# Two-step top-p graph attention layer followed by a top-two expert layer

A Trainium2 kernel in raw Bass, and a series of changes to it. Each change is traced through the code, then its result is given.

The kernel runs `STEPS = 2` attention steps over 1354 rows held as `T = 11` tiles: the tensor engine forms logits, the scalar engine exponentiates them into `probs`, and the vector engine finds a cut per row that keeps the top-p mass. Transposed probability tiles then multiply the node features, and the scalar engine copies each result out of PSUM banks 6 and 7, scaled by `rkept`. A router picks two of 64 experts per row; rounds of `CAP = 96` slots send rows through DRAM, and experts run in four groups of 16. Two sets of three PSUM banks (`SETS`) are reused across phases. Every order between engines comes from explicit semaphore counts, several of which start with a raised value that marks double buffers as free.

## The inputs

The reference program's inputs, by name, type and shape:

~~~text
x: float32 [1354, 128]
adj: float32 [1354, 1354]
L0_gnn_W1: float32 [64, 128]
L0_gnn_W2: float32 [64, 64]
L0_gnn_W3: float32 [64, 128]
L0_gnn_U1: float32 [2, 128, 128]
L0_gnn_U2: float32 [2, 128, 128]
L0_gnn_ln_g: float32 [128]
L0_gnn_ln_b: float32 [128]
L0_ffn_Wr: float32 [128, 64]
L0_ffn_br: float32 [64]
L0_ffn_W1: float32 [64, 128, 256]
L0_ffn_b1: float32 [64, 256]
L0_ffn_W2: float32 [64, 256, 128]
L0_ffn_b2: float32 [64, 128]
~~~

## The kernel

This version passes the check below. Parts that the changes do not touch are left out, as marked.

~~~python
import math
from contextlib import ExitStack
import concourse.bass as bass
from concourse import mybir
P = 128
N = 1354
D = 128
DA = 64
STEPS = 2
TOP_P = 0.9
EPS = 1e-5
T = -(-N // P)
NP = T * P
LAST = N - (T - 1) * P
E = 64
F = 256
FC = F // P
CAP = 96
ROUNDS = -(-N // CAP)
SLOTS = 16
GROUPS = E // SLOTS
WIDTH = (113, 25)
CHUNKS = tuple(N // w for w in WIDTH)
RANGE = math.log2(2 * N / (1.0 - TOP_P)) + 0.1
STEPS_OF_CUT = (6, 10)
RETRY = 6
PARTS = ((0, 6), (6, T))
EXACT = 32
FAR = float(E * CAP * 2)
def build(nc, x, adj_t, w1_t, w2_t, w3_t, u_t, ln_g, ln_b, wr, br, ew1, eb1, ew2, eb2, consts, out):
    BF16 = mybir.dt.bfloat16
    F32, I32, U32 = mybir.dt.float32, mybir.dt.int32, mybir.dt.uint32
    ALU = mybir.AluOpType
    ACT = mybir.ActivationFunctionType
    AX = mybir.AxisListType
    slot_x = nc.dram_tensor("slot_x", [E * CAP, D], F32, kind="Internal").ap()
    slot_y = nc.dram_tensor("slot_y", [E * CAP, D], F32, kind="Internal").ap()
    with ExitStack() as ctx:
        def sb(name, shape, dt=F32):
            return ctx.enter_context(nc.sbuf_tensor(name, shape, dt))
        def sem(name):
            return ctx.enter_context(nc.semaphore(name))
        adj = sb("adj", [P, T, NP])
        probs = sb("probs", [P, T, N])
        xraw = sb("xraw", [P, T, D])
        f0 = sb("f0", [P, T, D + 1])
        f1 = sb("f1", [P, T, D + 1])
        a1 = sb("a1", [P, T, D])
        t_a = sb("t_a", [P, NP])
        t_a2 = sb("t_a2", [P, NP])
        t_f1 = sb("t_f1", [P, NP])
        t_f2 = sb("t_f2", [P, NP])
        p_t = sb("p_t", [P, 2, T, P])
        q_t, k_t = (p_t[0:DA, b, :, :].rearrange("p t n -> p (t n)") for b in range(2))
        below = t_a2[:, 0:N]
        cand = sb("cand", [P, T, 8 * max(CHUNKS)])
        picked = below[:, 0:2 * 8 * max(CHUNKS)].rearrange("p (b c) -> p b c", b=2)
        column = t_f2[:, 0:N // 2].bitcast(mybir.dt.int16)
        raised = t_f2[:, N // 2:N].bitcast(BF16)
        most_tiles = max(b - a for a, b in PARTS)
        junk = t_a2[:, :].bitcast(BF16)[:, 0:most_tiles * 8 * max(CHUNKS)].rearrange("p (t c) -> p t c", t=most_tiles)
        w1s = sb("w1s", [D, DA])
        w2s = sb("w2s", [DA, DA])
# ... lines 64 to 79 left out
        zsum = sb("zsum", [P, T])
        target = sb("target", [P, T])
        lo = sb("lo", [P, T])
        hi = sb("hi", [P, T])
        mid = sb("mid", [P, T])
        mass = sb("mass", [P, T])
        above = sb("above", [P, T])
        found = sb("found", [P, T])
        hidden = sb("hidden", [P, T])
        one_i = sb("one_i", [P, T], I32)
        last7 = sb("last7", [P, T, 7])
        place = sb("place", [P, T, 8], U32)
        retop = sb("retop", [P, 1, 8])
        redone = sb("redone", [P, 1, 8])
        both = sb("both", [P, 2, T])
        both_i = sb("both_i", [1, 2, T], I32)
        some_i = sb("some_i", [1, 2], I32)
        some = sb("some", [1, 2])
        flags, ties = both[:, 0, :], both[:, 1, :]
# ... lines 99 to 120 left out
        def region(n):
            nonlocal at
            at += n
            return flat_s[:, at - n:at]
# ... lines 125 to 148 left out
        def small(*shape, dt=F32):
            nonlocal used
            size = math.prod(shape)
            used += size
            piece = flat_c[:, used - size:used]
            piece = piece if dt is F32 else piece.bitcast(dt)
            return piece if len(shape) == 1 else piece.rearrange("p (a b) -> p a b", a=shape[0])
# ... lines 156 to 163 left out
        slot_i = small(2, T, dt=I32)
        gate = small(2, T)
        gdiff = small(T)
        gexp = small(T)
        most = small(1)
        most_i = small(1, dt=I32)
        psum = ctx.enter_context(nc.psum_tensor("psum", [P, 8, 512], F32))
        flat = psum[:, :, :].rearrange("p b n -> p (b n)")
        SETS = [flat[:, 0:1536], flat[:, 1536:3072]]
        counts = SETS[1][0:1, NP:NP + 2 * T].rearrange("p (k t) -> p k t", k=2)
        s_x, s_adj, s_w, s_xr = sem("x_loaded"), sem("adj_loaded"), sem("weights_loaded"), sem("x_reloaded")
        s_zero, s_zeroed = sem("zero_tile_ready"), sem("slots_zeroed")
        s_col = sem("column_numbers_ready")
        s_flag, s_flagsum = sem("flags_ready"), sem("flags_summed")
        s_var, s_std = sem("variance_ready"), sem("std_ready")
        s_norm = sem("rows_normalised")
        s_tp, s_te = sem("transposes_done"), sem("transposes_copied")
        s_proj, s_projc = sem("projections_done"), sem("projections_copied")
        s_lg = [sem(f"logits_ready{n}") for n in range(STEPS)]
# ... lines 183 to 196 left out
        s_m, s_rk, s_rkc = sem("choices_ready"), sem("ranks_ready"), sem("ranks_read")
        s_cb, s_cbt, s_cbtc, s_b2 = sem("combine_ready"), sem("combine_transposed"), sem("combine_copied"), sem("bias_ready")
        s_most = sem("largest_count_ready")
        s_slot, s_sent = sem("slots_ready"), sem("tokens_sent")
        s_xg = sem("tokens_loaded")
        s_wl = [sem(f"expert_weights{s}") for s in range(SLOTS)]
        s_pass = sem("wait_passed")
        s_xt, s_xtf = sem("tokens_transposed"), sem("transpose_banks_freed")
        s_hp, s_hf = sem("hidden_ready"), sem("hidden_banks_freed")
        s_hd = sem("second_hidden_banks_freed")
        s_y, s_yf = sem("expert_out_ready"), sem("out_banks_freed")
        s_ys, s_yg = sem("expert_out_stored"), sem("outputs_gathered")
        s_acc, s_out = sem("result_ready"), sem("result_stored")
        block = ctx.enter_context(nc.Block())
        chunks = [(0, 512), (512, 512), (1024, N - 1024)]
        wide = [(0, 512), (512, 512), (1024, NP - 1024)]
        def rows(c):
            return P if c < T - 1 else LAST
        def hidden_bank(s, c):
            return psum[:, (2, 6)[s % 2] + c, 0:CAP]
        def held(eng, semaphore, value):
            eng.wait_ge(semaphore, value)
            eng.sem_inc(s_pass, 1)
        def each_round(eng, body):
            body(0)
            eng.wait_ge(s_most, 1)
            largest = eng.value_load(most_i[0:1, 0:1], min_val=0, max_val=N)
            with eng.Fori(1, ROUNDS) as r:
                with eng.If(largest > r * CAP):
                    body(r)
        @block.sync
        def _(sp):
# ... lines 229 to 241 left out
            def body(r):
                def group(g):
                    for s in range(SLOTS):
                        e = g * SLOTS + s
                        sp.wait_ge(s_y, r * E + e + 1)
                        sp.dma_start(rw1[:, s, :], ew1[bass.ds(e * D, D), :]).then_inc(s_wl[s], 16)
                        sp.dma_start(rw2[:, s, :, :], ew2[bass.ds(e * F, F), :].rearrange("(c p) d -> p c d", p=P)).then_inc(s_wl[s], 16)
                with sp.Fori(0, GROUPS) as g:
                    group(g)
            each_round(sp, body)
            sp.wait_ge(s_acc, 1)
            sp.dma_start(out[0:(T - 1) * P, :].rearrange("(t p) d -> p t d", p=P), acc[:, 0:T - 1, :]).then_inc(s_out, 16)
            sp.dma_start(out[(T - 1) * P:N, :], acc[0:LAST, T - 1, :]).then_inc(s_out, 16)
            sp.wait_ge(s_out, 32)
        @block.gpsimd
        def _(gp):
            nc.gpsimd.memset(zero, 0.0).then_inc(s_zero, 1)
            gp.iota(column, pattern=[[1, N]], base=0, channel_multiplier=0, allow_small_or_imprecise_dtypes=True).then_inc(s_col, 1)
            gp.wait_ge(s_zeroed, 16)
            def body(r):
                held(gp, s_slot, r + 1)
                for k in range(2):
                    for i in range(T):
                        gp.indirect_dma_start(out=slot_x, out_offset=bass.IndirectOffsetOnAxis(ap=slot_i[:, k, i:i + 1], axis=0),
                                              in_=xn[:, i, :], in_offset=None, bounds_check=E * CAP - 1, oob_is_err=False).then_inc(s_sent, 16)
                held(gp, s_sent, (r + 1) * (2 * T * 16))
                for q in range(GROUPS):
                    gp.dma_start(xg[:, q * SLOTS:(q + 1) * SLOTS, :],
                                 slot_x[q * SLOTS * CAP:(q + 1) * SLOTS * CAP, :].rearrange("(e c) d -> c e d", c=CAP)).then_inc(s_xg, 16)
                held(gp, s_ys, (r + 1) * (GROUPS * 16) + 16)
                for k in range(2):
                    for i in range(T):
                        gp.indirect_dma_start(out=yg[:, k, i, :], out_offset=None, in_=slot_y,
                                              in_offset=bass.IndirectOffsetOnAxis(ap=slot_i[:, k, i:i + 1], axis=0),
                                              bounds_check=E * CAP - 1, oob_is_err=False).then_inc(s_yg, 16)
            each_round(gp, body)
        @block.tensor
        def _(pe):
            def transposes(src, which, width=D):
                for i in range(T):
                    last = nc.tensor.transpose(SETS[which][0:width, i * P:(i + 1) * P], src[:, i, 0:width], ident)
                last.then_inc(s_tp, 1)
            pe.wait_ge(s_w, 16 * 7)
            pe.wait_ge(s_norm, 1)
            transposes(f0, 0)
            for n in range(STEPS):
                ta = t_a
                pe.wait_ge(s_te, 1 if n == 0 else 3)
                for c0, w in wide:
                    last = nc.tensor.matmul(SETS[1][0:DA, c0:c0 + w], w1s[:, :], ta[:, c0:c0 + w], start=True, stop=True)
                last.then_inc(s_proj, 1)
                for c0, w in wide:
                    last = nc.tensor.matmul(SETS[0][0:DA, c0:c0 + w], w3s[:, :], ta[:, c0:c0 + w], start=True, stop=True)
                last.then_inc(s_proj, 1)
                pe.wait_ge(s_projc, 3 * n + 1)
                for c0, w in wide:
                    last = nc.tensor.matmul(SETS[1][0:DA, c0:c0 + w], w2s[:, :], t_a2[0:DA, c0:c0 + w], start=True, stop=True)
                last.then_inc(s_proj, 1)
                pe.wait_ge(s_projc, 3 * n + 3)
                for i in range(T):
                    if i >= 2:
                        pe.wait_ge(s_exp[n], i - 1)
                    for c0, w in chunks:
                        last = nc.tensor.matmul(SETS[i % 2][:, c0:c0 + w], q_t[:, i * P:(i + 1) * P], k_t[:, c0:c0 + w], start=True, stop=True)
                    last.then_inc(s_lg[n], 1)
                pe.wait_ge(s_adj, 32)
                if n == 1:
                    pe.wait_ge(s_rs[0], 1)
                fin = f0 if n == 0 else f1
                for i in range(T):
# ... lines 312 to 314 left out
                    for c in range(T):
                        nc.tensor.matmul(ob, adj[0:rows(c), c, i * P:(i + 1) * P], fin[0:rows(c), c, 0:D + 1], start=(c == 0), stop=False)
                    nc.tensor.matmul(ob, ident, fin[:, i, 0:D + 1], start=False, stop=True).then_inc(s_r[n], 1)
                pe.wait_ge(s_rc[n], T)
                pe.wait_ge(s_exp[n], T)
                vin = f0 if n == 0 else a1
                for i in range(T + 1):
                    for part, (a, b) in enumerate(PARTS):
                        if i == a:
                            pe.wait_ge(s_flag, n * len(PARTS) + part + 1)
                            if a > 0:
                                pe.wait_ge(s_ptc[n], a)
                            for k in range(2):
                                last = nc.tensor.matmul(counts[:, k, a:b], ones[:, 0:1], both[:, k, a:b], start=True, stop=True)
                            last.then_inc(s_flagsum, 1)
                    if i < T:
                        pe.wait_ge(s_mask[n], i + 1)
                        if i >= 2:
                            pe.wait_ge(s_ptc[n], i - 1)
                        for c in range(T):
                            last = nc.tensor.transpose(SETS[i % 2][0:rows(c), c * P:(c + 1) * P], probs[:, i, c * P:c * P + rows(c)], ident)
                        last.then_inc(s_pt[n], 1)
                    if i >= 1:
                        j = i - 1
                        pe.wait_ge(s_ptc[n], j + 1)
                        if j >= 2:
                            pe.wait_ge(s_ac[n], j - 1)
                        for c in range(T):
                            last = nc.tensor.matmul(psum[:, 6 + j % 2, 0:D], p_t[0:rows(c), j % 2, c, :], vin[0:rows(c), c, 0:D], start=(c == 0), stop=(c == T - 1))
                        last.then_inc(s_a[n], 1)
                pe.wait_ge(s_ac[n], T)
                pe.wait_ge(s_rs[n], 1)
# ... lines 347 to 350 left out
                else:
                    transposes(f1, 1)
                    transposes(xraw, 0)
                    pe.wait_ge(s_te, 5)
            nc.tensor.drain().then_inc(s_y, SLOTS)
            for i in range(T):
                if i >= 2:
                    pe.wait_ge(s_hc, i - 1)
                ob = psum[:, 6 + i % 2, 0:D]
                for u, src in enumerate((t_f1, t_f2, t_a, t_a2)):
                    nc.tensor.matmul(ob, src[:, i * P:(i + 1) * P], us[:, u, :], start=(u == 0), stop=False)
                nc.tensor.matmul(ob, ident, f0[:, i, 0:D], start=False, stop=True).then_inc(s_h, 1)
            pe.wait_ge(s_norm, 2)
            transposes(xn, 0)
            pe.wait_ge(s_te, 6)
            for i in range(T):
                last = nc.tensor.matmul(SETS[1][:, i * E:(i + 1) * E], t_a[:, i * P:(i + 1) * P], wrs[:, :], start=True, stop=True, skip_group_check=True)
            last.then_inc(s_rl, 1)
            pe.wait_ge(s_m, 1)
            for i in range(T):
                ob = SETS[0][:, i * E:(i + 1) * E]
                nc.tensor.matmul(ob, tri, mm[:, i, :], start=True, stop=(i == 0))
                if i > 0:
                    nc.tensor.matmul(ob, ones, macc[:, i - 1, :], start=False, stop=True)
            nc.tensor.matmul(SETS[0][:, T * E:(T + 1) * E], ones, macc[:, T - 1, :], start=True, stop=True).then_inc(s_rk, 1)
            pe.wait_ge(s_cb, 1)
            pe.wait_ge(s_rlc, 1)
            for i in range(T):
                last = nc.tensor.transpose(SETS[1][0:E, i * P:(i + 1) * P], comb[:, i, :], ident)
            last.then_inc(s_cbt, 1)
            pe.wait_ge(s_cbtc, 1)
            pe.wait_ge(s_rkc, 1)
            for i in range(T):
                last = nc.tensor.matmul(SETS[0][:, i * D:(i + 1) * D], comb_t[:, i * P:(i + 1) * P], eb2s, start=True, stop=True)
            last.then_inc(s_b2, 1)
            def body(r):
                held(pe, s_xg, (r + 1) * (GROUPS * 16))
                for b in range(E // 4):
                    pe.wait_ge(s_xtf, r * (E // 4) + b + 1)
                    for k in range(4):
                        last = nc.tensor.transpose(psum[:, b % 2, k * CAP:(k + 1) * CAP], xg[:, 4 * b + k, :], ident[0:CAP, 0:CAP])
                    last.then_inc(s_xt, 1)
                held(pe, s_xtf, (r + 1) * (E // 4) + 2)
                def group(g):
                    for s in range(SLOTS + 1):
                        if s < SLOTS:
                            e = g * SLOTS + s
                            held(pe, s_wl[s], 32 * (r * GROUPS + g + 1))
                            pe.wait_ge(s_hf, r * E + e + 1)
                            pe.wait_ge(s_hd, r * E + e + 1)
                            for c in range(FC):
                                last = nc.tensor.matmul(hidden_bank(s, c), rw1[:, s, c * P:(c + 1) * P],
                                                        xgt[:, bass.ds(e, 1), :], start=True, stop=True)
                            last.then_inc(s_hp, 1)
                        if s >= 1:
                            e = g * SLOTS + s - 1
                            pe.wait_ge(s_hf, r * E + e + 3)
                            pe.wait_ge(s_hd, r * E + e + 3)
                            pe.wait_ge(s_yf, r * E + e + 1)
                            for c in range(FC):
                                last = nc.tensor.matmul(psum[0:CAP, 4 + (s - 1) % 2, 0:D], hid[:, (s - 1) % 2, c, 0:CAP], rw2[:, s - 1, c, :],
                                                        start=(c == 0), stop=(c == FC - 1))
                            last.then_inc(s_y, 1)
                with pe.Fori(0, GROUPS) as g:
                    group(g)
            each_round(pe, body)
        @block.scalar
        def _(act):
            def std(k):
                act.wait_ge(s_var, k)
                nc.scalar.activation(rstd[:, :], rstd[:, :], ACT.Sqrt).then_inc(s_std, 1)
            def copy_out(dst, which, k, width=D):
                act.wait_ge(s_tp, k)
                nc.scalar.activation(dst[0:width, :], SETS[which][0:width, 0:NP], ACT.Copy).then_inc(s_te, 1)
            std(1)
            copy_out(t_a, 0, 1)
            for n in range(STEPS):
                tmid = t_a2[0:DA, :]
                for k, (dst, which) in enumerate(((tmid, 1), (k_t[:, :], 0), (q_t[:, :], 1))):
                    act.wait_ge(s_proj, 3 * n + k + 1)
                    nc.scalar.activation(dst, SETS[which][0:DA, 0:NP], ACT.Copy).then_inc(s_projc, 1)
                if n == 0:
                    act.wait_ge(s_zeroed, 16)
                for i in range(T):
                    act.wait_ge(s_neg[n], i + 1)
                    nc.scalar.activation(probs[:, i, :], SETS[i % 2][:, 0:N], ACT.Exp, bias=negmax[:, i:i + 1],
                                         accum_out=zsum[:, i:i + 1])
                    nc.scalar.activation(cand[:, i, 0:8 * CHUNKS[n]], cand[:, i, 0:8 * CHUNKS[n]], ACT.Exp, bias=negmax[:, i:i + 1]).then_inc(s_exp[n], 1)
                rdst = f1 if n == 0 else xraw
                for i in range(T):
                    act.wait_ge(s_r[n], i + 1)
                    if n == 0:
                        nc.scalar.activation(rrow[:, i:i + 1], psum[:, 6 + i % 2, D:D + 1], ACT.Copy)
                    nc.scalar.activation(rdst[:, i, 0:D], psum[:, 6 + i % 2, 0:D], ACT.Copy).then_inc(s_rc[n], 1)
                adst = a1 if n == 0 else f1
                for i in range(T + 1):
                    if i < T:
                        act.wait_ge(s_pt[n], i + 1)
                        if i >= 2:
                            act.wait_ge(s_a[n], i - 1)
                        pt = p_t[:, i % 2, :, :].rearrange("p t n -> p (t n)")
                        nc.scalar.activation(pt[:, 0:NP - P], SETS[i % 2][:, 0:NP - P], ACT.Copy)
                        nc.scalar.activation(pt[0:LAST, NP - P:NP], SETS[i % 2][0:LAST, NP - P:NP], ACT.Copy).then_inc(s_ptc[n], 1)
                    if i >= 1:
                        j = i - 1
                        act.wait_ge(s_a[n], j + 1)
                        act.wait_ge(s_scale[n], j + 1)
                        nc.scalar.activation(adst[:, j, 0:D], psum[:, 6 + j % 2, 0:D], ACT.Copy, scale=rkept[:, j:j + 1]).then_inc(s_ac[n], 1)
                if n == 0:
                    copy_out(t_f1, 0, 2)
                    copy_out(t_a, 1, 3)
                else:
                    copy_out(t_a2, 1, 4)
                    copy_out(t_f2, 0, 5)
            for i in range(T):
                act.wait_ge(s_h, i + 1)
                nc.scalar.activation(hrow[:, i, :], psum[:, 6 + i % 2, 0:D], ACT.Copy).then_inc(s_hc, 1)
            std(2)
            std(3)
            copy_out(t_a, 0, 6)
            act.wait_ge(s_gd, 1)
            nc.scalar.activation(gexp, gdiff, ACT.Exp).then_inc(s_ge, 1)
            act.wait_ge(s_cbt, 1)
            nc.scalar.activation(comb_t[:, :], SETS[1][0:E, 0:NP], ACT.Copy).then_inc(s_cbtc, 1)
            nc.scalar.drain().then_inc(s_hf, 2)
            nc.scalar.drain().then_inc(s_ys, 16)
            def body(r):
                def group(g):
                    for s in range(SLOTS):
                        e = g * SLOTS + s
                        act.wait_ge(s_hp, r * E + e + 1)
                        if s >= 2:
                            act.wait_ge(s_y, SLOTS + r * E + e - 1)
                        nc.scalar.activation(hid[:, s % 2, 0, 0:CAP], hidden_bank(s, 0), ACT.Relu,
                                             bias=eb1s[:, bass.ds(e * FC, 1)]).then_inc(s_hf, 1)
                    act.wait_ge(s_yf, r * E + g * SLOTS + SLOTS + 2)
                    act.dma_start(slot_y[bass.ds(g * (SLOTS * CAP), SLOTS * CAP), :].rearrange("(e c) d -> c e d", c=CAP), ysb[0:CAP, :, :]).then_inc(s_ys, 16)
                with act.Fori(0, GROUPS) as g:
                    group(g)
            each_round(act, body)
        @block.vector
        def _(dve):
            V = nc.vector
            def settle():
                V.drain()
            def variance(src, k):
                for i in range(T):
                    V.bn_stats(stats[:, i, :], src(i))
                settle()
                for i in range(T):
                    V.bn_aggr(mv[:, i, :], stats[:, i, :])
                settle()
                V.tensor_scalar(rstd[:, :], mv[:, :, 1], EPS, None, ALU.add).then_inc(s_var, 1)
                dve.wait_ge(s_std, k)
                V.reciprocal(rstd[:, :], rstd[:, :])
                settle()
            def normalise(src, dst, k):
                variance(src, k)
                for i in range(T):
                    V.tensor_scalar(dst(i), src(i), mv[:, i, 0:1], rstd[:, i:i + 1], ALU.subtract, ALU.mult)
                settle()
# ... lines 512 to 514 left out
            V.memset(f1[:, :, D:D + 1], 1.0)
            V.drain().then_inc(s_norm, 1)
            def cumulate(a, b, eight):
                for j in range(8):
                    V.tensor_tensor(cum[:, a:b, j + 1], cum[:, a:b, j], eight[:, :, j], ALU.add)
                    settle()
            def update(a, b):
                V.tensor_tensor(yes[:, a:b], mass[:, a:b], target[:, a:b], ALU.is_lt)
                V.tensor_tensor(no[:, a:b], mass[:, a:b], target[:, a:b], ALU.is_ge)
                settle()
                V.copy_predicated(hi[:, a:b], yes[:, a:b], mid[:, a:b])
                V.copy_predicated(above[:, a:b], yes[:, a:b], mass[:, a:b])
                V.copy_predicated(lo[:, a:b], no[:, a:b], mid[:, a:b])
                settle()
            def row_mass(i):
                V.scalar_tensor_tensor(out=below[:, :], in0=probs[:, i, :], scalar=mid[:, i:i + 1], in1=probs[:, i, :],
                                       op0=ALU.is_ge, op1=ALU.mult, accum_out=mass[:, i:i + 1])
                settle()
            def halve_row(i):
                lo_i, hi_i, mid_i = (a[:, i:i + 1].bitcast(I32) for a in (lo, hi, mid))
                V.tensor_tensor(low_i[:, i:i + 1], lo_i, hi_i, ALU.bitwise_xor)
                V.tensor_tensor(high_i[:, i:i + 1], lo_i, hi_i, ALU.bitwise_and)
                settle()
                V.tensor_scalar(low_i[:, i:i + 1], low_i[:, i:i + 1], 1, None, ALU.arith_shift_right)
                settle()
                V.tensor_tensor(mid_i, low_i[:, i:i + 1], high_i[:, i:i + 1], ALU.add)
                settle()
                row_mass(i)
                update(i, i + 1)
# ... lines 544 to 560 left out
            def any_flag(flags, a, b):
                V.tensor_reduce(flag32[:, 0:1], flags[:, a:b], axis=AX.X, op=ALU.max)
                settle()
                V.transpose(flag32t[:, :], flag32[:, :])
                settle()
                V.tensor_reduce(flag1[:, :], flag32t[:, :], axis=AX.X, op=ALU.max)
                settle()
                V.tensor_copy(flag_i[:, :], flag1[:, :])
                settle()
                four = [dve.value_load(flag_i[q:q + 1, 0:1], min_val=0, max_val=2) for q in range(0, P, 32)]
                return four[0] + four[1] + four[2] + four[3]
# ... lines 572 to 626 left out
            V.memset(flag32[:, :], 0.0)
            V.memset(one_i[:, :], 1)
            dve.wait_ge(s_col, 1)
            for n in range(STEPS):
                width, chunk_count = WIDTH[n], CHUNKS[n]
                cands = 8 * chunk_count
                for i in range(T):
                    dve.wait_ge(s_lg[n], i + 1)
                    for c in range(chunk_count):
                        V.max(cand[:, i, 8 * c:8 * c + 8], SETS[i % 2][:, c * width:(N if c == chunk_count - 1 else (c + 1) * width)])
                    settle()
                    V.tensor_reduce(negmax[:, i:i + 1], cand[:, i, 0:cands:8], axis=AX.X, op=ALU.max)
                    settle()
                    V.tensor_scalar(negmax[:, i:i + 1], negmax[:, i:i + 1], -1.0, None, ALU.mult).then_inc(s_neg[n], 1)
                for part, (a, b) in enumerate(PARTS):
                    dve.wait_ge(s_exp[n], b)
                    V.tensor_scalar(target[:, a:b], zsum[:, a:b], TOP_P, None, ALU.mult)
                    V.tensor_scalar(lo[:, a:b], zsum[:, a:b], (1.0 - TOP_P) / (2 * N), None, ALU.mult)
                    V.memset(hi[:, a:b], 2.0)
# ... lines 646 to 663 left out
                            V.max(etop[:, i, :], picked[:, i % 2, 0:cands])
                        settle()
                    read_cut(a, b, cut, etop[:, a:b, :], done8[:, a:b, :], work8[:, a:b, :])
                    V.tensor_copy(ties[:, a:b], mass[:, a:b])
                    settle()
                    V.tensor_tensor(mass[:, a:b], hidden[:, a:b], cut[:, a:b], ALU.is_ge)
                    settle()
                    V.tensor_tensor(flags[:, a:b], flags[:, a:b], mass[:, a:b], ALU.max).then_inc(s_flag, 1)
                    dve.wait_ge(s_flagsum, n * len(PARTS) + part + 1)
                    sums = counts[:, :, a:b]
                    V.tensor_copy(both_i[:, :, a:b], sums)
                    V.tensor_reduce(some[:, :], sums, axis=AX.X, op=ALU.add)
                    settle()
                    V.tensor_copy(some_i[:, :], some[:, :])
                    settle()
                    opens = dve.value_load(some_i[0:1, 0:1], min_val=0, max_val=NP)
                    tied = dve.value_load(some_i[0:1, 1:2], min_val=0, max_val=NP)
                    scan = cand[:, a:b, :].rearrange("p t c -> p (t c)")[:, 0:N]
                    with dve.If(opens > 0):
# ... lines 683 to 685 left out
                    def scale_of(i):
                        if i >= a:
                            V.scalar_tensor_tensor(out=kept[:, i:i + 1], in0=zsum[:, i:i + 1], scalar=1e-12, in1=kept[:, i:i + 1], op0=ALU.mult, op1=ALU.max)
                        if i >= a + 1:
                            V.reciprocal(rkept[:, i - 1:i], kept[:, i - 1:i]).then_inc(s_scale[n], 1)
                    def last_scales():
                        settle()
                        scale_of(b - 1)
                        settle()
                        V.reciprocal(rkept[:, b - 1:b], kept[:, b - 1:b]).then_inc(s_scale[n], 1)
                    with dve.If(tied > 0):
                        V.tensor_tensor(high_i[:, a:b], cut[:, a:b].bitcast(I32), one_i[:, a:b], ALU.add)
# ... lines 698 to 711 left out
                        def raise_cut(i):
                            V.tensor_scalar(raised, column, mid[:, i:i + 1], lo[:, i:i + 1], ALU.is_gt, ALU.mult)
# ... lines 714 to 736 left out
                rdst = f1[:, :, 0:D] if n == 0 else xraw[:, :, :]
                V.tensor_tensor(rdst, rdst, rinv[:, :].unsqueeze(2).broadcast_to([P, T, D]), ALU.mult).then_inc(s_rs[n], 1)
            dve.wait_ge(s_hc, T)
            dve.wait_ge(s_xr, 16 * 5)
# ... lines 741 to 752 left out
            normalise(lambda i: x1[:, i, :], lambda i: xn[:, i, :], 3)
            V.drain().then_inc(s_norm, 1)
            dve.wait_ge(s_rl, 1)
            V.tensor_tensor(lg, SETS[1][:, 0:T * E].rearrange("p (t e) -> p t e", t=T), brs[:, :].unsqueeze(1).broadcast_to([P, T, E]), ALU.add).then_inc(s_rlc, 1)
            settle()
            for i in range(T):
                V.max(top[:, i, :], lg[:, i, :])
            settle()
            for i in range(T):
                V.max_index(idx8[:, i, :], top[:, i, :], lg[:, i, :])
            V.tensor_tensor(gdiff, top[:, :, 1], top[:, :, 0], ALU.subtract).then_inc(s_gd, 1)
            settle()
            for k in range(2):
# ... lines 766 to 772 left out
            settle()
            V.tensor_tensor(mm, m1, m2, ALU.add)
            settle()
            V.tensor_copy(macc[:, 0, :], mm[:, 0, :])
            settle()
            for i in range(1, T):
                V.tensor_tensor(macc[:, i, :], macc[:, i - 1, :], mm[:, i, :], ALU.add)
                settle()
            V.drain().then_inc(s_m, 1)
            dve.wait_ge(s_rk, 1)
            V.tensor_copy(ranks, SETS[0][:, 0:T * E].rearrange("p (t e) -> p t e", t=T))
            V.tensor_reduce(most, SETS[0][:, T * E:(T + 1) * E], axis=AX.X, op=ALU.max)
            settle()
            V.tensor_copy(most_i, most)
            V.drain().then_inc(s_rkc, 1)
            V.drain().then_inc(s_most, 1)
            for k, m in enumerate((m1, m2)):
                V.tensor_tensor(prod, ranks, m, ALU.mult)
                settle()
                V.tensor_reduce(rank[:, k, :], prod, axis=AX.X, op=ALU.add)
                settle()
            V.tensor_scalar(flag1[:, :], real, -FAR, FAR, ALU.mult, ALU.add)
            settle()
            for k in range(2):
                V.tensor_scalar(rank[:, k, T - 1:T], rank[:, k, T - 1:T], flag1[:, 0:1], None, ALU.add)
            V.tensor_scalar(base[:, :, :], eidx[:, :, :], float(CAP), -FAR, ALU.mult, ALU.add)
            settle()
            def first_sum():
                dve.wait_ge(s_ge, 1)
                V.tensor_scalar(gdiff, gexp, 1.0, None, ALU.add)
                settle()
                V.reciprocal(gate[:, 0, :], gdiff)
                settle()
                V.tensor_tensor(gate[:, 1, :], gexp, gate[:, 0, :], ALU.mult)
                settle()
                V.tensor_tensor(comb, m1, gate[:, 0, :].unsqueeze(2).broadcast_to([P, T, E]), ALU.mult)
                V.tensor_tensor(prod, m2, gate[:, 1, :].unsqueeze(2).broadcast_to([P, T, E]), ALU.mult)
                settle()
                V.tensor_tensor(comb, comb, prod, ALU.add)
                V.drain().then_inc(s_cb, 1)
                dve.wait_ge(s_b2, 1)
                V.tensor_tensor(acc[:, :, :], SETS[0][:, 0:NP].rearrange("p (t d) -> p t d", t=T), x1, ALU.add)
                settle()
                V.drain().then_inc(s_xtf, 2)
                V.drain().then_inc(s_yf, 2)
                V.drain().then_inc(s_hd, 2)
            def body(r):
                V.tensor_scalar(ok1[:, :, :], rank[:, :, :], 0.0, None, ALU.is_ge)
                V.tensor_scalar(ok2[:, :, :], rank[:, :, :], float(CAP), None, ALU.is_lt)
                V.tensor_tensor(slot[:, :, :], base[:, :, :], rank[:, :, :], ALU.add)
                settle()
                V.tensor_tensor(ok1[:, :, :], ok1[:, :, :], ok2[:, :, :], ALU.mult)
                settle()
                V.tensor_tensor(slot[:, :, :], slot[:, :, :], ok1[:, :, :], ALU.mult)
                settle()
                V.tensor_scalar(slot_i[:, :, :], slot[:, :, :], FAR, None, ALU.add)
                V.tensor_scalar(rank[:, :, :], rank[:, :, :], float(-CAP), None, ALU.add)
                V.memset(yg, 0.0)
                V.drain().then_inc(s_slot, 1)
                if isinstance(r, int):
                    first_sum()
                for b in range(E // 4):
                    dve.wait_ge(s_xt, r * (E // 4) + b + 1)
                    V.tensor_copy(xgt[:, 4 * b:4 * b + 4, :], psum[:, b % 2, 0:4 * CAP].rearrange("p (e c) -> p e c", e=4)).then_inc(s_xtf, 1)
                def group(g):
                    dve.wait_ge(s_ys, r * (GROUPS * 16) + g * 16 + 16)
                    for s in range(SLOTS + 1):
                        if s < SLOTS:
                            e = g * SLOTS + s
                            dve.wait_ge(s_hp, r * E + e + 1)
                            if s >= 2:
                                dve.wait_ge(s_y, SLOTS + r * E + e - 1)
                            V.tensor_scalar(hid[:, s % 2, 1, 0:CAP], hidden_bank(s, 1), eb1s[:, bass.ds(e * FC + 1, 1)], 0.0,
                                            ALU.add, ALU.max).then_inc(s_hd, 1)
                        if s >= 1:
                            e = g * SLOTS + s - 1
                            dve.wait_ge(s_y, SLOTS + r * E + e + 1)
                            V.tensor_copy(ysb[0:CAP, s - 1, :], psum[0:CAP, 4 + (s - 1) % 2, 0:D]).then_inc(s_yf, 1)
                with dve.Fori(0, GROUPS) as g:
                    group(g)
                dve.wait_ge(s_yg, (r + 1) * (2 * T * 16))
                for k in range(2):
                    V.tensor_tensor(yg[:, k, :, :], yg[:, k, :, :], gate[:, k, :].unsqueeze(2).broadcast_to([P, T, D]), ALU.mult)
                    settle()
                    V.tensor_tensor(acc[:, :, :], acc[:, :, :], yg[:, k, :, :], ALU.add)
                    settle()
            each_round(dve, body)
            V.drain().then_inc(s_acc, 1)
def kernel(x, adj, L0_gnn_W1, L0_gnn_W2, L0_gnn_W3, L0_gnn_U1, L0_gnn_U2, L0_gnn_ln_g, L0_gnn_ln_b,
           L0_ffn_Wr, L0_ffn_br, L0_ffn_W1, L0_ffn_b1, L0_ffn_W2, L0_ffn_b2):
# ... lines 863 to 891 left out
    args = [nc.dram_tensor(k, v.shape, mybir.dt.from_np(v.dtype), kind="ExternalInput").ap() for k, v in arrays.items()]
    out = nc.dram_tensor("out_0", (N, D), mybir.dt.float32, kind="ExternalOutput").ap()
# ... lines 894 to 896 left out
~~~

## The check

Each version is built for the chip and then run in the instruction-level simulator with its race detector on. The run must end, and the outputs must be finite and agree with the reference within bounds. A version can fail by a data race (a PSUM bank conflict among them), a semaphore race, a deadlock, NaN or inf, wrong values, a read of memory that it has not written, or a refusal by the build. The simulator fills memory that was never written with NaN and refuses most reads of bytes that still belong to an earlier tile.

## Change 1, to the kernel above

~~~diff
--- before.py
+++ after.py
@@ -203,7 +203,6 @@
         s_pass = sem("wait_passed")
         s_xt, s_xtf = sem("tokens_transposed"), sem("transpose_banks_freed")
         s_hp, s_hf = sem("hidden_ready"), sem("hidden_banks_freed")
-        s_hd = sem("second_hidden_banks_freed")
         s_y, s_yf = sem("expert_out_ready"), sem("out_banks_freed")
         s_ys, s_yg = sem("expert_out_stored"), sem("outputs_gathered")
         s_acc, s_out = sem("result_ready"), sem("result_stored")
@@ -212,8 +211,6 @@
         wide = [(0, 512), (512, 512), (1024, NP - 1024)]
         def rows(c):
             return P if c < T - 1 else LAST
-        def hidden_bank(s, c):
-            return psum[:, (2, 6)[s % 2] + c, 0:CAP]
         def held(eng, semaphore, value):
             eng.wait_ge(semaphore, value)
             eng.sem_inc(s_pass, 1)
@@ -397,15 +394,13 @@
                             e = g * SLOTS + s
                             held(pe, s_wl[s], 32 * (r * GROUPS + g + 1))
                             pe.wait_ge(s_hf, r * E + e + 1)
-                            pe.wait_ge(s_hd, r * E + e + 1)
                             for c in range(FC):
-                                last = nc.tensor.matmul(hidden_bank(s, c), rw1[:, s, c * P:(c + 1) * P],
+                                last = nc.tensor.matmul(psum[:, 2 + s % 2, c * CAP:(c + 1) * CAP], rw1[:, s, c * P:(c + 1) * P],
                                                         xgt[:, bass.ds(e, 1), :], start=True, stop=True)
                             last.then_inc(s_hp, 1)
                         if s >= 1:
                             e = g * SLOTS + s - 1
                             pe.wait_ge(s_hf, r * E + e + 3)
-                            pe.wait_ge(s_hd, r * E + e + 3)
                             pe.wait_ge(s_yf, r * E + e + 1)
                             for c in range(FC):
                                 last = nc.tensor.matmul(psum[0:CAP, 4 + (s - 1) % 2, 0:D], hid[:, (s - 1) % 2, c, 0:CAP], rw2[:, s - 1, c, :],
@@ -481,8 +476,10 @@
                         act.wait_ge(s_hp, r * E + e + 1)
                         if s >= 2:
                             act.wait_ge(s_y, SLOTS + r * E + e - 1)
-                        nc.scalar.activation(hid[:, s % 2, 0, 0:CAP], hidden_bank(s, 0), ACT.Relu,
-                                             bias=eb1s[:, bass.ds(e * FC, 1)]).then_inc(s_hf, 1)
+                        for c in range(FC):
+                            last = nc.scalar.activation(hid[:, s % 2, c, 0:CAP], psum[:, 2 + s % 2, c * CAP:(c + 1) * CAP], ACT.Relu,
+                                                        bias=eb1s[:, bass.ds(e * FC + c, 1)])
+                        last.then_inc(s_hf, 1)
                     act.wait_ge(s_yf, r * E + g * SLOTS + SLOTS + 2)
                     act.dma_start(slot_y[bass.ds(g * (SLOTS * CAP), SLOTS * CAP), :].rearrange("(e c) d -> c e d", c=CAP), ysb[0:CAP, :, :]).then_inc(s_ys, 16)
                 with act.Fori(0, GROUPS) as g:
@@ -815,7 +812,6 @@
                 settle()
                 V.drain().then_inc(s_xtf, 2)
                 V.drain().then_inc(s_yf, 2)
-                V.drain().then_inc(s_hd, 2)
             def body(r):
                 V.tensor_scalar(ok1[:, :, :], rank[:, :, :], 0.0, None, ALU.is_ge)
                 V.tensor_scalar(ok2[:, :, :], rank[:, :, :], float(CAP), None, ALU.is_lt)
@@ -836,18 +832,10 @@
                     V.tensor_copy(xgt[:, 4 * b:4 * b + 4, :], psum[:, b % 2, 0:4 * CAP].rearrange("p (e c) -> p e c", e=4)).then_inc(s_xtf, 1)
                 def group(g):
                     dve.wait_ge(s_ys, r * (GROUPS * 16) + g * 16 + 16)
-                    for s in range(SLOTS + 1):
-                        if s < SLOTS:
-                            e = g * SLOTS + s
-                            dve.wait_ge(s_hp, r * E + e + 1)
-                            if s >= 2:
-                                dve.wait_ge(s_y, SLOTS + r * E + e - 1)
-                            V.tensor_scalar(hid[:, s % 2, 1, 0:CAP], hidden_bank(s, 1), eb1s[:, bass.ds(e * FC + 1, 1)], 0.0,
-                                            ALU.add, ALU.max).then_inc(s_hd, 1)
-                        if s >= 1:
-                            e = g * SLOTS + s - 1
-                            dve.wait_ge(s_y, SLOTS + r * E + e + 1)
-                            V.tensor_copy(ysb[0:CAP, s - 1, :], psum[0:CAP, 4 + (s - 1) % 2, 0:D]).then_inc(s_yf, 1)
+                    for s in range(SLOTS):
+                        e = g * SLOTS + s
+                        dve.wait_ge(s_y, SLOTS + r * E + e + 1)
+                        V.tensor_copy(ysb[0:CAP, s, :], psum[0:CAP, 4 + s % 2, 0:D]).then_inc(s_yf, 1)
                 with dve.Fori(0, GROUPS) as g:
                     group(g)
                 dve.wait_ge(s_yg, (r + 1) * (2 * T * 16))
~~~

The change moves the second half of each expert's hidden layer from the vector engine to the scalar engine, puts both halves in one PSUM bank, and drops `s_hd`. Two things are to be checked: whether the `s_hf` counts alone cover both halves of `hid` and of their bank, and whether banks 2 and 3 are free of earlier readers before the first hidden matmul writes them.

For each expert the scalar engine issues two activations, `c` = 0 and 1, and only the second carries `last.then_inc(s_hf, 1)`. The Trainium skill's tensor engine page calls this engine's queue strict FIFO, so one count stands for both halves. A drain adds 2 beforehand. Hence `s_hf` at `r * E + e + 1` covers experts up to e - 2, the previous user of bank `2 + s % 2`, and `r * E + e + 3` covers expert e itself before its output matmuls read `hid`. The halves take columns 0 to 95 and 96 to 191; the second `start=True` clears written-bits, not data.

Bank 2 ends `SETS[0]`, and its last earlier reader is the sum into `acc`. The drain behind that sum adds 2 to `s_xtf`, and the tensor engine holds for 18 in round 0, that is 2 plus 16 `xgt` copies. Bank 3 begins `SETS[1]`, last read by the activation into `comb_t`. The scalar engine's drain that raises `s_hf` follows it, and the tensor engine also waits for `s_cbtc`. Both banks are free.

Verdict: it passes the check.

Result: the version passed the check.

## Change 2, to the kernel above

~~~diff
--- before.py
+++ after.py
@@ -454,7 +454,6 @@
                     if i >= 1:
                         j = i - 1
                         act.wait_ge(s_a[n], j + 1)
-                        act.wait_ge(s_scale[n], j + 1)
                         nc.scalar.activation(adst[:, j, 0:D], psum[:, 6 + j % 2, 0:D], ACT.Copy, scale=rkept[:, j:j + 1]).then_inc(s_ac[n], 1)
                 if n == 0:
                     copy_out(t_f1, 0, 2)
@@ -481,8 +480,10 @@
                         act.wait_ge(s_hp, r * E + e + 1)
                         if s >= 2:
                             act.wait_ge(s_y, SLOTS + r * E + e - 1)
-                        nc.scalar.activation(hid[:, s % 2, 0, 0:CAP], hidden_bank(s, 0), ACT.Relu,
-                                             bias=eb1s[:, bass.ds(e * FC, 1)]).then_inc(s_hf, 1)
+                        for c in range(FC):
+                            last = nc.scalar.activation(hid[:, s % 2, c, 0:CAP], psum[:, 2 + s % 2, c * CAP:(c + 1) * CAP], ACT.Relu,
+                                                        bias=eb1s[:, bass.ds(e * FC + c, 1)])
+                        last.then_inc(s_hf, 1)
                     act.wait_ge(s_yf, r * E + g * SLOTS + SLOTS + 2)
                     act.dma_start(slot_y[bass.ds(g * (SLOTS * CAP), SLOTS * CAP), :].rearrange("(e c) d -> c e d", c=CAP), ysb[0:CAP, :, :]).then_inc(s_ys, 16)
                 with act.Fori(0, GROUPS) as g:
@@ -633,7 +634,7 @@
                 for i in range(T):
                     dve.wait_ge(s_lg[n], i + 1)
                     for c in range(chunk_count):
-                        V.max(cand[:, i, 8 * c:8 * c + 8], SETS[i % 2][:, c * width:(N if c == chunk_count - 1 else (c + 1) * width)])
+                        V.max(cand[:, i, 8 * c:8 * c + 8], SETS[i % 2][:, c * width:min(N, (c + 1) * width)])
                     settle()
                     V.tensor_reduce(negmax[:, i:i + 1], cand[:, i, 0:cands:8], axis=AX.X, op=ALU.max)
                     settle()
~~~

The change drops the scalar engine's wait on `s_scale`, has it apply Relu to both hidden halves from one bank, and ends each `V.max` slice at `min(N, (c + 1) * width)`. Two things are to be checked: whether `rkept[:, j:j + 1]` is written before the scaled copy reads it, and whether the scalar engine reads each hidden half where the matmuls into `hidden_bank` left it.

`rkept[:, i - 1:i]` is written by the reciprocal in `scale_of(i)`, one tile behind: the same call first reads `kept[:, i:i + 1]`. That reciprocal raises `s_scale[n]`. For j = 0 of step 0 the scaled copy's own wait is now `s_a[0]` at 1 alone. The tensor engine raises it at i = 1, behind `s_flag` at 1, `s_mask[0]` at 2 and `s_ptc[0]` at 1. The mask counts announce `probs` tiles 0 and 1 to the transposes; none of these counts is the reciprocal's own, and no printed line puts the reciprocal ahead of them. The scaled copy into `a1` therefore reads `rkept[:, 0:1]` unordered with its write: a data race.

`hidden_bank(s, c)` is bank 2 + c or 6 + c, columns 0 to 95. For s = 0 the scalar engine takes half 1 from bank 2, columns 96 to 191, though it lies in bank 3; for s = 1 it takes half 0 from bank 3 instead of bank 6. The vector engine also still writes half 1 of `hid`. Experts follow both steps, so the race comes first. The `V.max` slices also stop at 1243 and 1350 of 1354 columns, which changes values but no order between engines.

Verdict: it fails with a data race.

Result: the version failed with a data race.

~~~text
RaceCondition: Single-core race (core 0)
READ(rkept) without proper synchronization with prior op WRITE(rkept) which is DVE instruction #2921, but this READ is only synchronized with DVE instructions through #2917.
Prior Instruction I-6015 : DVE Reciprocal out=[dt.float32@rkept_set:[[11, 128], [1, 1]]] in=[dt.float32@kept_set:[[11, 128], [1, 1]]]  update:S[kept_scale_ready0]++1
Current Instruction I-3342 : ACT Activation wait:S[attention_ready0]>=1 out=[dt.float32@a1_set:[[1408, 128], [1, 128]]] in=[dt.float32@psum_set+3072:[[4096, 128], [1, 128]], 0, dt.float32@rkept_set:[[11, 128], [1, 1]], 0] func=ActivationFunctionType.Copy  update:S[attention_copied0]++1
~~~

## Change 3, on top of change 1

~~~diff
--- before.py
+++ after.py
@@ -170,7 +170,6 @@
         psum = ctx.enter_context(nc.psum_tensor("psum", [P, 8, 512], F32))
         flat = psum[:, :, :].rearrange("p b n -> p (b n)")
         SETS = [flat[:, 0:1536], flat[:, 1536:3072]]
-        counts = SETS[1][0:1, NP:NP + 2 * T].rearrange("p (k t) -> p k t", k=2)
         s_x, s_adj, s_w, s_xr = sem("x_loaded"), sem("adj_loaded"), sem("weights_loaded"), sem("x_reloaded")
         s_zero, s_zeroed = sem("zero_tile_ready"), sem("slots_zeroed")
         s_col = sem("column_numbers_ready")
@@ -319,10 +318,8 @@
                     for part, (a, b) in enumerate(PARTS):
                         if i == a:
                             pe.wait_ge(s_flag, n * len(PARTS) + part + 1)
-                            if a > 0:
-                                pe.wait_ge(s_ptc[n], a)
                             for k in range(2):
-                                last = nc.tensor.matmul(counts[:, k, a:b], ones[:, 0:1], both[:, k, a:b], start=True, stop=True)
+                                last = nc.tensor.matmul(psum[0:1, 7, 256 + k * T + a:256 + k * T + b], ones[:, 0:1], both[:, k, a:b], start=True, stop=True)
                             last.then_inc(s_flagsum, 1)
                     if i < T:
                         pe.wait_ge(s_mask[n], i + 1)
@@ -667,7 +664,7 @@
                     settle()
                     V.tensor_tensor(flags[:, a:b], flags[:, a:b], mass[:, a:b], ALU.max).then_inc(s_flag, 1)
                     dve.wait_ge(s_flagsum, n * len(PARTS) + part + 1)
-                    sums = counts[:, :, a:b]
+                    sums = psum[0:1, 7, 256:256 + 2 * T].rearrange("p (k t) -> p k t", k=2)[:, :, a:b]
                     V.tensor_copy(both_i[:, :, a:b], sums)
                     V.tensor_reduce(some[:, :], sums, axis=AX.X, op=ALU.add)
                     settle()
~~~

The change moves the flag and tie sums from `counts` to columns 256 onward of PSUM bank 7, for writer and reader, and drops the `s_ptc` wait before them. Two things are to be checked: whether bank 7 has no open accumulation group or conflicting scalar-engine read when these matmuls start, and whether the vector engine finishes reading `sums` before a later matmul disturbs them.

Bank 7 takes the attention results of odd j, `psum[:, 6 + j % 2, 0:D]`. For the first part the tensor engine has passed `s_rc[0]` at 11, so earlier scalar reads are over. For the second part, at i = 6, the group for j = 3 is closed, j = 4 went to bank 6 and j = 5 has not begun, so no group is open.

The scalar engine's reads are another matter. By i = 6 the tensor engine has waited for `s_ptc[0]` at 5 and `s_ac[0]` at 3. At its own i = 4 the scalar engine raises `s_ptc[0]` to 5 and only then copies j = 3 out of bank 7, raising `s_ac[0]` to 4. `s_flag` at 2 does not count that copy, and the dropped wait asked for `s_ptc[n]` at 6, raised after it. The matmul writes partition 0 of bank 7 while the copy may still read it. The Trainium skill's PSUM page makes this a collision even on disjoint columns.

`sums` itself, columns 256 to 277, is not overwritten by later matmuls into columns 0 to 128. The unordered bank access decides.

Verdict: it fails with a data race.

Result: the version failed with a data race.

~~~text
PsumBankConflict: PSUM bank conflict (core 0): PE WRITE(psum) and the earlier Activation READ(psum) both use PSUM bank 7, partitions 0-31, and nothing orders them: the earlier instruction is Activation instruction #63 and engine PE is only synchronized with Activation instructions through #62. Two engines may not access one 2048-byte PSUM bank within the same 32-partition quadrant at the same time, reads included and whether or not their bytes overlap (here partitions 0-127 on Activation and 0-0 on PE): the bank is one single-ported RAM per partition and the hardware does not arbitrate. On trn2 the NEFF runs to completion and NRT reports TRAINIUM_NC_ERROR_TYPE_PSUM_COLLISION (NRT_EXEC_COMPLETED_WITH_ERR, code 1004), a colliding read can return corrupted data and a colliding Activation or DVE write is mostly dropped; measured for every pairing of a PE write, an Activation read or write and a DVE read or write in one block, clean across quadrants and across banks. Order the two with a semaphore wait, or put them on different banks. (neuron-cc's scheduler fences such pairs, in a pass concourse does not run; Tile serializes the accesses to each PSUM bank.)
[cut]
~~~
